# A change to a kernel

A Trainium2 kernel in raw Bass. Each change is traced through the code before it is run; then its result is given, and at the end why.

## The inputs

The reference program's inputs, by name, type and shape:

~~~text
x: float32 [2, 1024, 256]
ctx_1024: float32 [2, 64, 256]
mask_BxSxS2_bk1: bool [2, 1024, 64]
L0_attn_w_q: float32 [16, 256, 64]
L0_attn_w_k: float32 [16, 256, 64]
L0_attn_w_v: float32 [16, 256, 64]
L0_attn_w_o: float32 [1024, 256]
L0_xattn_W_kv: float32 [256, 512]
L0_xattn_b_kv: float32 [512]
L0_xattn_W_q: float32 [256, 256]
L0_xattn_b_q: float32 [256]
L0_xattn_W1: float32 [256, 1024]
L0_xattn_b1: float32 [1024]
L0_xattn_W2: float32 [1024, 256]
L0_xattn_b2: float32 [256]
L0_ffn_Wr: float32 [256, 8]
L0_ffn_br: float32 [8]
L0_ffn_W1: float32 [8, 256, 1024]
L0_ffn_b1: float32 [8, 1024]
L0_ffn_W2: float32 [8, 1024, 256]
L0_ffn_b2: float32 [8, 256]
L1_attn_W_qkv: float32 [256, 768]
L1_attn_b_qkv: float32 [768]
L1_attn_W_proj: float32 [256, 256]
L1_attn_b_proj: float32 [256]
L1_xattn_wq: float32 [256, 256]
L1_xattn_wk: float32 [256, 256]
L1_xattn_wv: float32 [256, 256]
L1_xattn_wo: float32 [256, 256]
L1_ffn_clip_x: float32 [1]
L1_ffn_clip_down: float32 [1]
L1_ffn_w_gate: float32 [704, 256]
L1_ffn_w_up: float32 [704, 256]
L1_ffn_w_down: float32 [256, 704]
~~~

## The kernel

This version passes the check below. Parts that the changes do not touch are left out, as marked.

~~~python
from contextlib import ExitStack
import concourse.bass as bass
from concourse import mybir
F32 = mybir.dt.float32
FR = mybir.dt.float32r
BF = mybir.dt.bfloat16
U8 = mybir.dt.uint8
I32 = mybir.dt.int32
ALU = mybir.AluOpType
ACT = mybir.ActivationFunctionType
AX = mybir.AxisListType
B, S, D, T = 2, 1024, 256, 2048
NT = T // 128
EPS = 1e-5
class Token:
    def __init__(self, lane):
        self.lane, self.wanted, self.value = lane, False, None
class Lane:
    def __init__(self, name, sem):
        self.name, self.sem, self.items = name, sem, []
    def do(self, fn, *need):
        t = Token(self)
        for n in need:
            if n is not None:
                n.wanted = True
        self.items.append((fn, [n for n in need if n is not None], t))
        return t
    def number(self):
        v = 0
        for _, _, t in self.items:
            if isinstance(t, DmaToken):
                continue
            if t.wanted:
                v += 1
                t.value = v
# ... lines 36 to 53 left out
    def __init__(self, sem, value):
        self.sem, self.value, self.wanted = sem, value, True
class DmaSems:
    def __init__(self, sems):
        self.sems, self.n, self.last = sems, 0, [None] * len(sems)
    def start(self, lane, out, in_, *need):
        k = self.n % len(self.sems)
        t = DmaToken(self.sems[k], 16 * (self.n // len(self.sems) + 1))
        need = [x for x in need if x is not None]
        if self.last[k] is not None:
            need.append(self.last[k])
        for x in need:
            x.wanted = True
        lane.items.append((lambda e: e.dma_start(out, in_), need, t))
        self.last[k] = t
        self.n += 1
        return t
def program(nc, A, out, upto=99):
    ctx = ExitStack()
    with ctx:
        def sem(name):
            return ctx.enter_context(nc.semaphore(name))
        PE, AC, VE, GP, SP = (Lane(n, sem(f"done_{n}")) for n in ("pe", "act", "dve", "pool", "sp"))
# ... lines 77 to 79 left out
        def sb(c, name, shape, dt=F32):
            return c.enter_context(nc.sbuf_tensor(name, shape, dt))
        PS = ctx.enter_context(nc.psum_tensor("PS", [128, 8, 512], F32))
        def mm(o, l, r, start, stop, *need, shared=False):
            return PE.do(lambda e: e.matmul(o, l, r, start=start, stop=stop, skip_group_check=shared), *need)
        def mm3(o, l, r, lo, first, last, *need, shared=False):
            (lh, ll), (rh, rl) = l, r
            mm(o, lh, rh, first, False, *need, shared=shared)
            mm(o, ll, rh, False, False, shared=shared)
            return mm(o, lh, rl, False, last, shared=shared)
        ident = sb(ctx, "ident", [128, 128])
        identb = sb(ctx, "identb", [128, 128], BF)
        X = sb(ctx, "X", [128, NT, D])
# ... lines 93 to 103 left out
        C_BK, C_BQ, C_B1, C_MB1, C_LQ, C_LK = 0, 2, 4, 12, 76, 80
        def turn(xh, xl, tile0, n, bank, tX, tfree, col0=None):
            done = []
            col0 = tile0 * 128 if col0 is None else col0
            freed = [None, None]
            for i in range(0, n, 2):
                bk = bank[(i // 2) % 2]
                fr = freed[(i // 2) % 2]
                for j in range(2):
                    for k in range(2):
                        src = X[:, tile0 + i + j, k * 128:(k + 1) * 128]
                        dst = PS[:, bk, k * 256 + j * 128:k * 256 + (j + 1) * 128]
                        t = PE.do(lambda e, dst=dst, src=src: e.transpose(dst, src, ident[:, :]),
                                  tX[i + j], t_ident, fr, tfree)
                c = col0 + i * 128
                ps = PS[:, bk, :].rearrange("p (k n) -> p k n", k=2)
                h, lo = xh[:, :, c:c + 256], xl[:, :, c:c + 256]
                a = AC.do(lambda e, h=h, ps=ps: e.activation(h, ps, ACT.Copy), t, tfree)
                v = VE.do(lambda e, h=h, lo=lo, ps=ps: e.tensor_tensor(lo, ps, h.bitcast(F32), ALU.subtract), a)
                freed[(i // 2) % 2] = v
                done += [v, v]
            return done
# ... lines 126 to 130 left out
            def chain(fn):
                def step():
                    c["t"] = VE.do(fn, c["t"])
                return step
            def stats(j, t):
                def step():
                    c["t"] = VE.do(lambda e: e.bn_stats(st_s[:, j, :], X[:, j, :]), t)
                return step
            def aggr(j):
                def step():
                    c["a"] = VE.do(lambda e: e.bn_aggr(st_a[:, j, :], st_s[:, j, :]), c["t"])
                    if j == hi - 1:
                        c["t"] = c["a"]
                return step
            def apply(j):
                def step():
                    res[j] = VE.do(lambda e: e.tensor_scalar(
                        X[:, j, :], X[:, j, :], st_a[:, j, 0:1], st_r[:, 0, j:j + 1], ALU.subtract, ALU.mult), c["t"])
                return step
# ... lines 150 to 158 left out
        def norm(tiles, tY):
            res = {}
            for step in norm_steps(tiles, tY, res):
                step()
            return [res[j] for j in tiles]
        def split(hi, lo, raw, *need):
            a = GP.do(lambda e: e.tensor_copy(hi, raw), *need)
            return GP.do(lambda e: e.tensor_tensor(lo, raw, hi.bitcast(F32), ALU.subtract), a)
        def split_v(hi, lo, raw, *need):
            a = VE.do(lambda e: e.tensor_copy(hi, raw), *need)
            return VE.do(lambda e: e.tensor_tensor(lo, raw, hi.bitcast(F32), ALU.subtract), a)
        tX = [t_x[j // 4] for j in range(NT)]
        def l0_attention(tX):
            c = ExitStack()
            xh, xl = sb(c, "a_xh", [128, 2, S], FR), sb(c, "a_xl", [128, 2, S], FR)
            V = sb(c, "a_V", [128, 8, 1024])
            Z = sb(c, "a_Z", [128, 8, S])
            QS = [[sb(c, f"a_QS{i}{j}", [128, S], FR) for j in range(2)] for i in range(2)]
            KH = [[sb(c, f"a_KH{i}{j}", [128, S], FR) for j in range(2)] for i in range(2)]
            KL = [[sb(c, f"a_KL{i}{j}", [128, S], FR) for j in range(2)] for i in range(2)]
            P = [sb(c, f"a_P{i}", [128, S]) for i in range(3)]
            PT = [sb(c, f"a_PT{i}", [128, 8, 512]) for i in range(2)]
# ... lines 181 to 192 left out
            SB = [0, 2]
            TB = 4
            ZB = 6
            wfree, wr_free = [None], [None]
            def weights(src, split=split):
                r = ld.start(SP, wr[:, :], src, wr_free[0])
                s = split(wh[:, :], wl[:, :], wr[:, :], r, wfree[0])
                wr_free[0] = s
                return s
            xfree = vfree = zfree = pfree = yfree = None
            outX = list(tX)
            for b in range(B):
# ... lines 205 to 229 left out
                def proj(p, u, w, PB, free):
# ... lines 231 to 238 left out
                    R = [slice(0, 64), slice(64, 128)]
# ... lines 240 to 353 left out
        tX = l0_attention(tX)
# ... lines 355 to 358 left out
        xh, xl = sb(ctx, "xh", [128, 2, T], FR), sb(ctx, "xl", [128, 2, T], FR)
        def add_row(tX, r, *need):
            return [GP.do(lambda e, j=j: e.tensor_tensor(X[:, j, :], X[:, j, :], rows[:, r, :], ALU.add),
                          tX[j], t_rows, *need) for j in range(NT)]
        def turned(tX, free):
            return turn(xh, xl, 0, NT, [6, 7], tX, free)
        early = ctx
# ... lines 366 to 372 left out
        def l1_prepare(old):
            ready1["wp"] = ld.start(SP, s_wp[:, :, :], A["s_wp"].rearrange("(g p) n -> p g n", p=128), old)
            ready1["bm"] = ld.start(SP, s_bm[:, :], A["s_bm"], old)
            r = ld.start(SP, s_wr[:, :], A["s_wv"], old)
            ready1["wv"] = t = split(s_vh[:, :], s_vl[:, :], s_wr[:, :], r, old)
            r = ld.start(SP, s_wr[:, :], A["s_wqk"][0], t)
            ready1["w"] = t = split(s_wh[:, :], s_wl[:, :], s_wr[:, :], r, old)
            ready1["next"] = ld.start(SP, s_wr[:, :], A["s_wqk"][1], t)
            z0 = GP.do(lambda e: e.memset(s_V1[:, :, :, 16:32], 0.0), old)
            ready1["V"] = GP.do(lambda e: e.memset(s_V1[:, :, :, 16:17], 1.0), z0)
        def l0_rest(tX):
            cm = ExitStack()
# ... lines 385 to 401 left out
            E = s_V1[:, 0:2, :, :].rearrange("p a h n -> p (a h n)").rearrange("p (j n) -> p j n", n=64)
            sm = sb(c, "c_sm", [128, 3, NT])
            kp = "(k p) n -> p k n"
            old = tX[-1]
            d = lambda o, i: ld.start(SP, o, i, old)
            t_wq = d(wq[:, :, :], A["c_wq"].rearrange(kp, p=128))
            t_wkv = d(wkv[:, :, :], A["c_wkv"].rearrange(kp, p=128))
            t_ct = d(ct[:, :, :], A["ctxT"].rearrange(kp, p=128))
            t_wr = d(wr[:, :, :], A["m_wr"].rearrange(kp, p=128))
            t_b2 = d(b2[:, :], A["m_b2"])
            s_wq = split_v(wqh[:, :, :], wql[:, :, :], wq[:, :, :], t_wq, old)
            s_wr = split_v(wrh[:, :, :], wrl[:, :, :], wr[:, :, :], t_wr, old)
            rawfree = [None, None]
            def load(W, w1, w2, used):
                a = ld.start(SP, raw1[:, :, :], w1.rearrange(kp, p=128), old, rawfree[0])
                b = ld.start(SP, raw2[:, :, :], w2.rearrange(kp, p=128), old, rawfree[1])
                rawfree[0] = split(W["w1h"][:, :, :], W["w1l"][:, :, :], raw1[:, :, :], a, old, used)
                rawfree[1] = split(W["w2h"][:, :, :], W["w2l"][:, :, :], raw2[:, :, :], b, old, used)
                return rawfree[1]
            ready = {-1: load(Ws[0], A["c_w1"], A["c_w2"], None)}
            tx = turned(tX, old)
            xb = add_row(tx, 1)
            ready[0] = load(Ws[1], A["m_w1"][0], A["m_w2"][0], None)
            for m in range(2):
                for k in range(2):
                    t = mm(PS[:, 0, m * 128:(m + 1) * 128], wkv[:, k, m * 128:(m + 1) * 128], ct[:, k, :],
                           k == 0, k == 1, t_wkv, t_ct, old)
            for m in range(2):
                tk = AC.do(lambda e, m=m: e.activation(kT[:, m, :], PS[:, 0, m * 128:(m + 1) * 128], ACT.Identity,
                                                       bias=cols[:, C_BK + m:C_BK + m + 1]), t, t_cols, old)
            for b in range(B):
# ... lines 433 to 435 left out
            for b in range(B):
                tv = VE.do(lambda e, b=b: e.tensor_tensor(v[:, b, :], PS[0:64, 1, b * 256:(b + 1) * 256],
                                                          rows[0:64, 0, :], ALU.add), t, t_rows, old)
            n, fr, tq = 0, {2: None, 3: None, 4: None}, {}
            for g in range(4):
                for m in range(2):
# ... lines 442 to 444 left out
                    for k in range(2):
                        t = mm3(PS[:, bk, :], (wqh[:, k, ms], wql[:, k, ms]), (xh[:, k, cs], xl[:, k, cs]), None,
                                k == 0, k == 1, s_wq, tx[4 * g + 3], fr[bk])
                    fr[bk] = AC.do(lambda e, m=m, cs=cs, bk=bk: e.activation(
                        qT[:, m, cs], PS[:, bk, :], ACT.Identity, bias=cols[:, C_BQ + m:C_BQ + m + 1]), t, t_cols)
                tq[g] = fr[bk]
            ta = {}
            for b in range(B):
                for j in range(8):
                    jj = 8 * b + j
                    for k in range(2):
                        t = mm(PS[:, 5, j * 64:(j + 1) * 64], qT[:, k, jj * 128:(jj + 1) * 128],
                               kT[:, k, b * 64:(b + 1) * 64], k == 0, k == 1, tq[jj // 4], tk,
                               ta.get("d0") if b else None)
                ps = PS[:, 5, :].rearrange("p (j n) -> p j n", j=8)
# ... lines 460 to 499 left out
            S_ = lambda i, h: sc[:, i, 8 * h:8 * h + 8]
            MX, LO, DM, TM, FL, SU, GG, DH = range(8)
# ... lines 502 to 515 left out
                def total(tau):
                    v(lambda e: e.tensor_tensor(dd, l, bc(tau), ALU.subtract))
                    v(lambda e: e.scalar_tensor_tensor(dd, dd, 0.0, dd, ALU.max, ALU.mult))
                    v(lambda e: e.tensor_reduce(s_(SU), dd, AX.X, ALU.add))
# ... lines 520 to 533 left out
            def turn_pair(j):
                for i in range(2):
                    for k in range(2):
                        t = PE.do(lambda e, i=i, k=k: e.transpose(
                            PS[:, 7, k * 256 + i * 128:k * 256 + (i + 1) * 128], X[:, j + i, k * 128:(k + 1) * 128],
                            ident[:, :]), tX[j + i], b7[0])
                cs = slice(j * 128, (j + 2) * 128)
                ps = PS[:, 7, :].rearrange("p (k n) -> p k n", k=2)
                a = AC.do(lambda e: e.activation(xh[:, :, cs], ps, ACT.Copy), t)
                b7[0] = VE.do(lambda e: e.tensor_tensor(xl[:, :, cs], ps, xh[:, :, cs].bitcast(F32), ALU.subtract), a)
                return b7[0]
            def norm_group(g):
                tX[4 * g:4 * g + 4] = norm(list(range(4 * g, 4 * g + 4)), [res[j] for j in range(4 * g, 4 * g + 4)])
            def turn_half(g, i):
                t = turn_pair(4 * g + 2 * i)
                for j in (4 * g + 2 * i, 4 * g + 2 * i + 1):
                    res[j] = tx[j] = t
                if i:
                    tin.update({(e, g): [t] for e in range(8)})
            def logits(g):
                for j in range(4 * g, 4 * g + 4):
                    for k in range(2):
                        cs = slice(j * 128, j * 128 + 128)
                        t = mm3(PS[:, 7, (j % 4) * 8:(j % 4) * 8 + 8], (xh[:, k, cs], xl[:, k, cs]),
                                (wrh[:, k, :], wrl[:, k, :]), None, k == 0, k == 1, tx[j], s_wr, b7[0])
                br = rows[:, 4, 0:8].unsqueeze(1).to_broadcast([128, 4, 8])
                tL0[g] = b7[0] = VE.do(lambda e: e.tensor_tensor(
                    L[:, 4 * g:4 * g + 4, :], PS[:, 7, 0:32].rearrange("p (j n) -> p j n", n=8), br, ALU.add), t)
            def gates_turn(g):
                for q in range(4):
                    t = PE.do(lambda e, q=q: e.transpose(PS[0:8, 7, q * 128:(q + 1) * 128], G[:, 4 * g + q, :],
                                                         ident[:, :]), tG[g // 2], b7[0])
                tb2[g] = b7[0] = AC.do(lambda e: e.activation(gT[:, g * 512:(g + 1) * 512], PS[0:8, 7, :], ACT.Copy), t)
            def gated_bias(g, i):
                j = 4 * g + 2 * i
                for q in range(2):
                    t = mm(PS[:, 7, q * 256:(q + 1) * 256], gT[:, (j + q) * 128:(j + q + 1) * 128], b2[:, :], True, True,
                           tb2[g], t_b2, b7[0])
                b7[0] = VE.do(lambda e: e.tensor_tensor(
                    X[:, j:j + 2, :], PS[:, 7, :].rearrange("p (q n) -> p q n", q=2), X[:, j:j + 2, :], ALU.add),
                    t, res[j], res[j + 1])
                res[j] = res[j + 1] = b7[0]
# ... lines 576 to 589 left out
            def pump(k):
                for _ in range(k):
                    if pumps:
                        h, fn = pumps.pop(0)
                        if h != state["h"]:
                            state["h"], state["t"] = h, tL0[2 * h + 1]
                        state["t"] = VE.do(fn, state["t"], tL0[2 * h])
                        if not pumps or pumps[0][0] != h:
                            tG[h] = state["t"]
            def start_pumps(h):
                pumps.extend((h, fn) for fn in entmax(h))
# ... lines 601 to 608 left out
            def next_weights(e):
                ready[e + 2] = load(Ws[(e + 1) % 2], A["m_w1"][e + 2], A["m_w2"][e + 2], used[e])
# ... lines 611 to 678 left out
        MAGIC = 12582912.0
        IR = [128] * 5 + [64]
        f_w = [sb(ctx, "f_w0", [128, 6, D])]
        f_ws = sb(ctx, "f_ws", [128, 3, 14])
        f_q, f_loads = [None] * 14, {}
        def f_load(i, old):
            d = lambda o, i_: ld.start(SP, o, i_, old)
            if i < 2:
                n = ("f_wg", "f_wu")[i]
                a = d(f_w[i][:, 0:5, :], A[n][0:640, :].rearrange("(a p) n -> p a n", p=128))
                b = d(f_w[i][0:64, 5, :], A[n][640:704, :])
                f_loads.update({6 * i + r: a if r < 5 else b for r in range(6)})
            else:
                a = d(f_w[2][:, :, :], A["f_wd"].rearrange("(a p) n -> p a n", p=128))
                f_loads.update({12: a, 13: a})
        def f_round_steps(ks, eng, old):
            steps, c = [], {}
            for k in ks:
                i, r = divmod(k, 6)
                n = IR[r] if k < 12 else 128
                ap = f_w[i][0:n, r, :]
                mx, sc, iv = (f_ws[0:n, q, k:k + 1] for q in range(3))
                def a(ap=ap, mx=mx, k=k):
                    c["t"] = VE.do(lambda e: e.tensor_reduce(mx, ap, AX.X, ALU.max, apply_absolute_value=True),
                                   old, f_loads[k])
                def b(mx=mx, sc=sc):
                    c["t"] = VE.do(lambda e: e.tensor_scalar(sc, mx, 1.0 / 127.0, None, ALU.mult), c["t"])
                def d(sc=sc, iv=iv):
                    c["t"] = VE.do(lambda e: e.reciprocal(iv, sc), c["t"])
                def g(ap=ap, iv=iv, k=k):
                    t = eng.do(lambda e: e.tensor_scalar(ap, ap, iv, 127.0, ALU.mult, ALU.min), c["t"])
                    f_q[k] = eng.do(lambda e: e.tensor_scalar(ap, ap, -128.0, MAGIC, ALU.max, ALU.add), t)
                steps += [a, b, d, g]
            return steps
        def l1_attention(tX, tx):
            c = ExitStack()
            wr, wh, wl, wp, Bm, V1 = s_wr, s_wh, s_wl, s_wp, s_bm, s_V1
            TQK = [[[sb(c, f"s_T{i}{q}{h}", [128, S], FR) for h in range(2)] for q in range(2)] for i in range(2)]
            R = 4
# ... lines 718 to 720 left out
            P = [sb(c, f"s_P{i}", [128, S]) for i in range(3)]
# ... lines 722 to 729 left out
            def weights(g):
                t = split(wh[:, :], wl[:, :], wr[:, :], loaded[0], wfree[0])
                loaded[0] = ld.start(SP, wr[:, :], A["s_wqk"][(g + 1) % 4], t)
                return t
            xb = add_row(tx, 3)
            NB, TBK, ZB, MB = [0, 1], [2, 4], 6, 7
            bfree = {0: tX[11], 1: tX[11], 2: old, 4: old, 6: old, 7: old}
            wvh, wvl = (x[:, :].rearrange("p (k n) -> p k n", k=2) for x in (s_vh, s_vl))
            def values(b, kt, bk, free):
                cs = slice(b * S + kt * 128, b * S + kt * 128 + 128)
                for k in range(2):
                    t = mm3(PS[:, bk, 0:256], (xh[:, k, cs], xl[:, k, cs]), (wvh[:, k, :], wvl[:, k, :]), None,
                            k == 0, k == 1, ready1["wv"], bfree[bk], tx[8 * b + 7])
                bfree[bk] = VE.do(lambda e, kt=kt, bk=bk: e.tensor_tensor(
                    V1[:, kt, :, 0:16], PS[:, bk, 0:256].rearrange("p (h n) -> p h n", h=16),
                    rows[:, 2, :].rearrange("p (h n) -> p h n", h=16), ALU.add), t, free, z1)
                return bfree[bk]
# ... lines 747 to 766 left out
            def gather(h):
                g, j = h // 4, h % 4
                rs = slice(32 * j, 32 * j + 32)
                i = h % R
                res = []
                for qd in range(4):
                    q, k = TQK[g % 2][0][qd // 2], TQK[g % 2][1][qd % 2]
                    ds = slice(32 * qd, 32 * qd + 32)
                    for o, s_ in ((Qs[i], q), (Ks[i], k)):
                        res.append(mv.start(SP, o[ds, :].bitcast(F32), s_[rs, :].bitcast(F32), tstage[g], qfree.get(h - R)))
                tbuf[g % 2] = (tbuf[g % 2] if j else []) + res
                return res
# ... lines 779 to 781 left out
            NH = 32
# ... lines 783 to 792 left out
            def sums(b, g, bk):
                for j in range(8):
                    t = mm(PS[:, bk, 4 * j:4 * j + 4], Zs[b][:, g, j * 128:(j + 1) * 128], Bm[:, 16:128:32], True, True,
                           t_bm, bfree[bk], zdone[16 * b + 4 * g + 3])
                r = rc[:, ng[0] % 2, :]
                bfree[bk] = zn[(b, g)] = VE.do(lambda e: e.reciprocal(r, PS[:, bk, 0:32]), t, tsp.get(1))
                ng[0] += 1
            def spread(b, g, bk):
                i = ng[0] - 1
                for half in range(2):
                    r = rc[:, i % 2, 16 * half:16 * half + 16]
                    tsp[half] = AC.do(lambda e, half=half, r=r: e.activation(
                        rx[half][:, :].rearrange("p (h n) -> p h n", n=32),
                        r.unsqueeze(2).to_broadcast([128, 16, 32]), ACT.Copy), zn[(b, g)], rexp.get(half))
            def scale(b, g, half, bk):
                for j in range(4):
                    t = mm(PS[:, bk, j * 128:(j + 1) * 128], rx[half][:, j * 128:(j + 1) * 128], ident[:, :],
                           True, True, tsp[half], bfree[bk])
                rexp[half] = t
                z = Zs[b][:, g, half * 512:half * 512 + 512]
                bfree[bk] = zdone[("n", b)] = VE.do(lambda e: e.tensor_tensor(z, z, PS[:, bk, :], ALU.mult), t)
            def project(b, j, bk):
                jj = 8 * b + j
                for g in range(4):
                    t = mm(PS[:, bk, 0:256], Zs[b][:, g, j * 128:(j + 1) * 128], wp[:, g, :], g == 0, g == 3,
                           zdone[("n", b)], t_wp, bfree[bk])
                bfree[bk] = outX[jj] = VE.do(lambda e: e.tensor_tensor(X[:, jj, :], PS[:, bk, 0:256], X[:, jj, :],
                                                                       ALU.add), t, xb[jj])
            def norm4(j, bk):
                slow.extend(norm_steps(list(range(j, j + 4)), outX[j:j + 4], outX))
            def finish(b, g):
                pieces.extend([(sums, b, g), (spread, b, g), (scale, b, g, 0), (scale, b, g, 1)])
                if g == 3:
                    for q in range(2):
                        pieces.extend([(project, b, j) for j in range(4 * q, 4 * q + 4)])
                        pieces.append((norm4, 8 * b + 4 * q))
            def pv(h, kt):
# ... lines 830 to 833 left out
                if kt == 7:
# ... lines 835 to 839 left out
                    tz[h] = a
                    zdone[h] = a
            LAG_M, LAG_S, LAG_P = 9, 13, 15
            for x in range(8 * NH + LAG_P):
                n, i = divmod(x, 8)
                def natural(half, x=x, n=n, i=i):
                    z = 2 * x + half
                    t = mm(PS[:, half, :], Qs[n % R][:, i * 128:(i + 1) * 128],
                           Ks[n % R][:, half * 512:half * 512 + 512], True, True, tN.get(z - 2), bfree[half],
                           *got[n])
                    tN[z] = VE.do(lambda e: e.tensor_reduce(
                        nm2[:, n % 2, i, half:half + 1], PS[:, half, :], AX.X, ALU.max, negate=True), t,
                        tred.get(n - 2))
                    if z % 16 == 15:
                        tred[n] = VE.do(lambda e: e.tensor_reduce(nm[:, n % 2, :], nm2[:, n % 2, :, :], AX.X,
                                                                  ALU.min), tN[z], tnm.get(n - 2))
                if x == 8:
                    f_load(0, old)
                if x == 40:
                    slow.extend(f_round_steps(range(6), GP, old))
                if n < NH:
                    if i == 0 and n % 4 == 0 and n // 4 + 1 < 8:
                        wn = weights(n // 4 + 1)
                    natural(0)
                h, i = divmod(x - LAG_M, 8)
                if i == 0 and 0 <= h < NH:
                    t = PE.do(lambda e, h=h: e.transpose(PS[0:8, MB, 0:128], nm[:, h % 2, :], ident[:, :]),
                              tred[h], bfree[MB])
                    tnm[h] = t
# ... lines 869 to 874 left out
                    trow[h] = [mv.start(SP, q[r:r + 1, :].bitcast(F32), m_[:, h % 2, :].bitcast(F32), v,
                                        tN[16 * h + 15]) for r, m_ in ((16, mh), (80, ml))]
                w_ = x - LAG_S
                if 0 <= w_ < 8 * NH:
                    h, kt = divmod(w_, 8)
                    bk = TBK[w_ % 2]
                    for half in range(2):
                        t = mm(PS[:, bk + half, :], Ks[h % R][:, kt * 128:(kt + 1) * 128],
                               Qs[h % R][:, half * 512:half * 512 + 512], True, True, tE.get((divmod(w_ - 2, 8))),
                               bfree[bk], *trow[h])
                    tE[(h, kt)] = AC.do(lambda e, bk=bk, w_=w_: e.activation(
                        P[w_ % 3][:, :].rearrange("p (a n) -> p a n", a=2), PS[:, bk:bk + 2, :], ACT.Exp, scale=0.25),
                        t, tPV.get(divmod(w_ - 3, 8)), old)
                    if kt == 7:
                        qfree[h] = t
                        if h + R < NH:
                            got[h + R] = gather(h + R)
                if x < 8 * NH:
                    natural(1)
                y = x - LAG_P
                if 0 <= y < 8 * NH:
                    pv(*divmod(y, 8))
                    if y // 8 == 15:
# ... lines 898 to 903 left out
                for _ in range(2):
                    if slow:
                        slow.pop(0)()
                n, i = divmod(x, 8)
                if i in (2, 6) and n % 4 < 2 and n // 4 + 1 < 8:
                    t = proj(n // 4 + 1, 2 * (n % 4) + (i == 6), wn)
                    if n % 4 == 1 and i == 6:
                        wfree[0] = t
            bfree[ZB] = zdone[2 * 16 - 1]
            for i, p in enumerate(pieces):
                p[0](*p[1:], (MB, ZB)[i % 2])
                while slow:
                    slow.pop(0)()
            c.close()
            return outX
        def l1_cross(tX):
            c = ExitStack()
            raw = {n: sb(c, f"x_{n}", [128, 2, D]) for n in ("wq", "wk", "wv", "wo")}
            wqh, wql = sb(c, "x_wqh", [128, 2, D], FR), sb(c, "x_wql", [128, 2, D], FR)
            ct = sb(c, "x_ct", [128, 2, 128])
            kT = sb(c, "x_kT", [128, 2, 128])
            hm = sb(c, "x_hm", [128, 8])
            Kh = [[sb(c, f"x_Kh{b}{m}", [128, 512], FR) for m in range(2)] for b in range(2)]
            Kl = [[sb(c, f"x_Kl{b}{m}", [128, 512], FR) for m in range(2)] for b in range(2)]
            Vb = [sb(c, f"x_V{b}", [128, 8, 32]) for b in range(2)]
            mk = sb(c, "x_mk", [128, NT, 64], U8)
            cap = sb(c, "x_cap", [128, NT, 64])
            qh, ql = xh, xl
            NE = 6
            E = [sb(c, f"x_E{i}", [128, 1024]) for i in range(NE)]
            Kf = E[0][:, 0:512].rearrange("p (h n) -> p h n", n=64)
            PT = [sb(c, f"x_PT{i}", [128, 8, 512]) for i in range(2)]
            sm = sb(c, "x_sm", [128, 3, 16])
            rd = sb(c, "x_rd", [128, 2, 3, 16])
            zT = [s_V1[:, 2 * i:2 * i + 2, :, :].rearrange("p a h n -> p a (h n)") for i in range(2)]
            old = tX[-1]
            kp = "(k p) n -> p k n"
            d = lambda o, i: ld.start(SP, o, i, old)
            tw = {n: d(raw[n][:, :, :], A[f"x_{n}"].rearrange(kp, p=128)) for n in raw}
            t_ct = d(ct[:, :, :], A["ctxT"].rearrange(kp, p=128))
            t_hm = d(hm[:, :], A["x_hm"])
            t_mk = d(mk[:, :, :], A["x_mask"].rearrange("(j p) n -> p j n", p=128))
            s_wq = split(wqh[:, :, :], wql[:, :, :], raw["wq"][:, :, :], tw["wq"], old)
            a = GP.do(lambda e: e.tensor_scalar(cap[:, :, :], mk[:, :, :], 0.0, 3e38, ALU.is_equal, ALU.mult), t_mk, old)
            t_cap = GP.do(lambda e: e.tensor_scalar(cap[:, :, :], cap[:, :, :], -1e10, None, ALU.add), a)
            tx = turned(tX, old)
            for m in range(2):
                for k in range(2):
                    t = mm(PS[:, 0, m * 128:(m + 1) * 128], raw["wk"][:, k, m * 128:(m + 1) * 128], ct[:, k, :],
                           k == 0, k == 1, tw["wk"], t_ct, old)
            tk = VE.do(lambda e: e.tensor_copy(kT[:, :, :], PS[:, 0, 0:256].rearrange("p (m n) -> p m n", m=2)), t, old)
            for b in range(B):
                for m in range(2):
                    a = VE.do(lambda e, b=b, m=m: e.tensor_tensor(
                        Kf[:, :, :], kT[:, m, b * 64:(b + 1) * 64].unsqueeze(1).to_broadcast([128, 8, 64]),
                        hm[:, :].unsqueeze(2).to_broadcast([128, 8, 64]), ALU.mult), tk, t_hm, old)
                    tk = split_v(Kh[b][m][:, :], Kl[b][m][:, :], E[0][:, 0:512], a)
            tv = old
            f = old
            for b in range(B):
                a = VE.do(lambda e, b=b: e.memset(Vb[b][:, :, :], 0.0), old)
                for r in range(2):
                    for k in range(2):
                        t = mm(PS[64 * r:64 * r + 64, 1, 0:256], ct[:, k, b * 64:(b + 1) * 64], raw["wv"][:, k, :],
                               k == 0, k == 1, tw["wv"], t_ct, f)
                for r in range(2):
# ... lines 970 to 972 left out
            tv = f
            fr, tq = {}, {}
            for g in range(4):
                cs = slice(g * 512, g * 512 + 512)
                bks = [4 + 2 * (g % 2) + m for m in range(2)]
                for m, bk in enumerate(bks):
                    ms = slice(m * 128, m * 128 + 128)
                    for k in range(2):
                        t = mm3(PS[:, bk, :], (wqh[:, k, ms], wql[:, k, ms]), (xh[:, k, cs], xl[:, k, cs]), None,
                                k == 0, k == 1, s_wq, tx[4 * g + 3], fr.get(bk))
                for m, bk in enumerate(bks):
                    a = AC.do(lambda e, m=m, cs=cs, bk=bk: e.activation(
                        qh[:, m, cs], PS[:, bk, :], ACT.Copy, scale=0.25), t)
                    fr[bk] = VE.do(lambda e, m=m, cs=cs, bk=bk: e.scalar_tensor_tensor(
                        ql[:, m, cs], PS[:, bk, :], 0.25, qh[:, m, cs].bitcast(F32), ALU.mult, ALU.subtract), a)
                tq[g] = fr[bks[1]]
            fw = {2: old, 3: old}
            def f_turn(n, bk, free):
                i, r = divmod(n, 6)
                w = IR[r]
                for k in range(2):
                    if i < 2:
# ... lines 995 to 1011 left out
            f_load(2, old)
            sfree = {0: f, 1: fw[3]}
            tf = {4: fr[4], 5: fr[5]}
            bo = [fr[6], fr[7]]
            tT, ex, tPVz, res, o_r, tsub, tev, tn, tzT = {}, {}, {}, {}, {}, {}, {}, {}, {}
            def scores(j):
                b = j // 8
                s0 = 2 * (j % 2)
                cs = slice(j * 128, j * 128 + 128)
                for m in range(2):
                    t = mm3(PS[:, s0 + m, :], (qh[:, m, cs], ql[:, m, cs]), (Kh[b][m][:, :], Kl[b][m][:, :]), None,
                            True, True, tq[j // 4], tk, sfree[j % 2])
                e3 = E[j % NE][:, :].rearrange("p (h n) -> p h n", h=16)
                ps = PS[:, s0:s0 + 2, :].rearrange("p a (h n) -> p (a h) n", n=64)
                cp = cap[:, j, :].unsqueeze(1).to_broadcast([128, 16, 64])
                sfree[j % 2] = VE.do(lambda e: e.tensor_tensor(e3, ps, cp, ALU.min), t, t_cap, tT.get(j - NE))
                t = VE.do(lambda e: e.tensor_reduce(sm[:, j % 3, :], e3, AX.X, ALU.max), sfree[j % 2], tsub.get(j - 3))
                mx = sm[:, j % 3, :].unsqueeze(2).to_broadcast([128, 16, 64])
                tsub[j] = GP.do(lambda e: e.tensor_tensor(e3, e3, mx, ALU.subtract), t)
            def exps(j):
                ex[j] = AC.do(lambda e: e.activation(E[j % NE][:, :], E[j % NE][:, :], ACT.Exp), tsub[j])
            def normalize(j):
                e3 = E[j % NE][:, :].rearrange("p (h n) -> p h n", h=16)
                rb = rd[:, 1, j % 3, :].unsqueeze(2).to_broadcast([128, 16, 64])
                t = VE.do(lambda e: e.tensor_reduce(rd[:, 0, j % 3, :], e3, AX.X, ALU.add), ex[j], tn.get(j - 3))
                t = VE.do(lambda e: e.reciprocal(rd[:, 1, j % 3, :], rd[:, 0, j % 3, :]), t)
                tn[j] = (GP if j % 2 else VE).do(lambda e: e.tensor_tensor(e3, e3, rb, ALU.mult), t)
            def transposes(j):
                g, q = divmod(j, 4)
                for p in range(8):
                    t = PE.do(lambda e, p=p: e.transpose(PS[:, 4 + p // 4, (p % 4) * 128:(p % 4 + 1) * 128],
                                                         E[j % NE][:, p * 128:(p + 1) * 128], ident[:, :]),
                              tn[j], tf[4 + p // 4])
                    if p % 4 == 3:
                        tf[4 + p // 4] = AC.do(lambda e, k=p // 4: e.activation(
                            PT[g % 2][:, 4 * k:4 * k + 4, q * 128:q * 128 + 128],
                            PS[:, 4 + k, :].rearrange("p (a n) -> p a n", a=4), ACT.Copy), t, tPVz.get(g - 2))
                tT[j] = t
                tev[j] = tf[5]
            def weigh(j):
                if j % 4 != 3:
                    return
                g = j // 4
                for m in range(2):
                    for p in range(4):
                        t = mm(PS[32 * p:32 * p + 32, 6 + m, :], Vb[g // 2][:, 4 * m + p, :], PT[g % 2][:, 4 * m + p, :],
                               True, True, tev[j], tv, bo[m])
                    tPVz[g] = t
                    tzT[g] = AC.do(lambda e, m=m: e.activation(zT[g % 2][:, m, :], PS[:, 6 + m, :], ACT.Copy),
                                   t, o_r.get(4 * g - 5))
                    bo[m] = tzT[g]
            def project(j):
                if j % 2 == 0:
                    return
                for i in (j - 1, j):
                    bk = 6 + i % 2
                    for k in range(2):
                        t = mm(PS[:, bk, 0:256], zT[(i // 4) % 2][:, k, (i % 4) * 128:(i % 4 + 1) * 128],
                               raw["wo"][:, k, :], k == 0, k == 1, tzT[i // 4], tw["wo"], bo[i % 2])
                    o_r[i] = t
                    bo[i % 2] = res[i] = VE.do(lambda e, i=i, bk=bk: e.tensor_tensor(
                        X[:, i, :], PS[:, bk, 0:256], X[:, i, :], ALU.add), t, tx[i])
            slow, quiet, outX = [], f_round_steps(range(6, 14), VE, old), {}
            def abs_max(j):
                f_amax[j] = VE.do(lambda e: e.tensor_reduce(f_am[:, j:j + 1], X[:, j, :], AX.X, ALU.max,
                                                            apply_absolute_value=True), outX[j])
# ... lines 1078 to 1101 left out
        def l1_mlp(tX):
            c = ExitStack()
            old = tX[-1]
            wT, dT, ws, tq = f_wT, f_dT, f_ws, f_q
            sg = sb(c, "f_sg", [128, 12])
            dg = sb(c, "f_dg", [128, 2, 128])
            sd = sb(c, "f_sd", [128, D])
            cl = sb(c, "f_cl", [128, 2])
            s4 = sb(c, "f_s4", [128, 2])
            am = f_am
            s1 = sb(c, "f_s1", [128, 12])
            xq = sb(c, "f_xq", [128, 2, T], BF)
            Xr = [sb(c, f"f_Xr{i}", [128, D]) for i in range(3)]
            H = sb(c, "f_H", [128, 6, T])
# ... lines 1116 to 1120 left out
            a = AC.do(lambda e: e.activation(s4[:, :], cl[:, :], ACT.Exp, scale=-1.0), t_cl, old)
            a = VE.do(lambda e: e.tensor_scalar(s4[:, :], s4[:, :], 1.0, 127.0, ALU.add, ALU.mult), a)
            t_s4 = VE.do(lambda e: e.reciprocal(s4[:, :], s4[:, :]), a)
            t_wT, t_dT = f_turned[1], f_turned[2]
            for k in range(2):
                t = VE.do(lambda e, k=k: e.tensor_scalar(dg[:, k, :], ident[:, :], ws[:, 1, 12 + k:13 + k], None, ALU.mult),
                          tq[12 + k])
                t = mm(PS[:, 2, k * 128:(k + 1) * 128], ones[:, :], dg[:, k, :], True, True, t, old, t_ones)
            t_sd = VE.do(lambda e: e.tensor_copy(sd[:, :], PS[:, 2, 0:256]), t, old)
            def scale_of(amax, which, *need):
                o = 4 * which
                t = VE.do(lambda e: e.tensor_reduce(s1[:, o:o + 1], amax, AX.X, ALU.max), *need)
                t = GP.do(lambda e: e.partition_all_reduce(s1[:, o + 1:o + 2], s1[:, o:o + 1], 128,
                                                           bass.bass_isa.ReduceOp.max), t)
                t = VE.do(lambda e: e.tensor_tensor(s1[:, o + 2:o + 3], s1[:, o + 1:o + 2], s4[:, which:which + 1],
                                                    ALU.mult), t, t_s4)
                return VE.do(lambda e: e.reciprocal(s1[:, o + 3:o + 4], s1[:, o + 2:o + 3]), t)
            t = f_amax[NT - 1]
            t_sx = scale_of(am[:, 0:NT], 0, t)
            for r in range(12):
                w = IR[r % 6]
                t_sg = VE.do(lambda e, r=r, w=w: e.tensor_scalar(sg[0:w, r:r + 1], ws[0:w, 1, r:r + 1], s1[0:w, 2:3], None,
                                                                 ALU.mult), t_sx, tq[r])
            xf, xr = {3: t, 4: t}, {}
            f3 = {3: old, 4: old}
            tx = []
            for j in range(NT):
                r = j % 3
                t = VE.do(lambda e, j=j, r=r: e.tensor_scalar(Xr[r][:, :], X[:, j, :], s1[:, 3:4], 127.0, ALU.mult, ALU.min),
                          t_sx, xr.get(j - 3))
                t = VE.do(lambda e, r=r: e.tensor_scalar(Xr[r][:, :], Xr[r][:, :], -128.0, MAGIC, ALU.max, ALU.add), t)
                bk = 3 + (j // 2) % 2
                for k in range(2):
# ... lines 1154 to 1157 left out
                if j % 2:
                    f3[bk] = AC.do(lambda e, j=j, bk=bk: e.activation(
                        xq[:, :, (j - 1) * 128:(j + 1) * 128], PS[:, bk, :].rearrange("p (k n) -> p k n", k=2), ACT.Copy,
                        bias=-MAGIC), u)
                    tx += [f3[bk], f3[bk]]
            n = 0
            ts, tH = {}, {}
            t_am = VE.do(lambda e: e.memset(am[:, 16:40], 0.0), t_sx)
            def maximum(n):
                g, r = divmod(n, 6)
                w, cs = IR[r], slice(g * 512, g * 512 + 512)
                return VE.do(lambda e: e.tensor_reduce(am[0:w, 16 + n:17 + n], H[0:w, r, cs], AX.X, ALU.max,
                                                       apply_absolute_value=True), tH[n], t_am)
            gf = {0: old, 1: t_sd, 2: t_sd, 3: f3[3], 4: f3[4], 5: old, 6: old, 7: old}
            for g in range(4):
                for r in range(6):
                    w = IR[r]
                    cs = slice(g * 512, g * 512 + 512)
                    b0 = 2 * (n % 4)
# ... lines 1177 to 1188 left out
                    else:
                        t = AC.do(lambda e, up=up, h=h, scale=scale: e.activation(h, up, ACT.Copy, scale=scale), t)
                        gf[b0] = gf[b0 + 1] = t
                        tH[n] = GP.do(lambda e, n=n, w=w, h=h: e.tensor_tensor(h, h, sil[n % 2][0:w, :], ALU.mult), t)
                    if n:
                        maximum(n - 1)
# ... lines 1195 to 1198 left out
            for g in range(4):
                for r in (0, 2, 3, 4, 5, 1):
                    w, cs = IR[r], slice(g * 512, g * 512 + 512)
                    eng = GP if r == 1 else VE
                    t = eng.do(lambda e, w=w, r=r, cs=cs: e.tensor_scalar(H[0:w, r, cs], H[0:w, r, cs], s1[0:w, 7:8], 127.0,
                                                                         ALU.mult, ALU.min), t_sh)
                    t = eng.do(lambda e, w=w, r=r, cs=cs: e.tensor_scalar(H[0:w, r, cs], H[0:w, r, cs], -128.0, MAGIC,
                                                                         ALU.max, ALU.add), t)
                    th[g] = AC.do(lambda e, w=w, r=r, cs=cs: e.activation(Hq[0:w, r, cs], H[0:w, r, cs], ACT.Copy,
                                                                          bias=-MAGIC), t)
            t_sdh = VE.do(lambda e: e.tensor_scalar(sd[:, :], sd[:, :], s1[:, 6:7], None, ALU.mult), t_sh, t_sd)
            outX = []
            res, yf, yr = {}, {0: gf[0], 1: gf[2], 2: gf[4], 3: gf[6]}, {}
            for j in range(NT):
                bk = 2 * (j % 4)
                for r in range(6):
                    w = IR[r]
                    t = mm(PS[:, bk, 0:256], Hq[0:w, r, j * 128:(j + 1) * 128], dT[0:w, r, :], r == 0, r == 5,
                           th[j // 4], t_dT, yf[j % 4])
                yf[j % 4] = VE.do(lambda e, j=j, bk=bk: e.tensor_tensor(yt[j % 2][:, :], PS[:, bk, 0:256], sd[:, :],
                                                                       ALU.mult), t, t_sdh)
                res[j] = VE.do(lambda e, j=j: e.tensor_tensor(X[:, j, :], X[:, j, :], yt[j % 2][:, :], ALU.add), yf[j % 4])
                if j % 4 == 3:
                    outX += norm(list(range(j - 3, j + 1)), [res[i] for i in range(j - 3, j + 1)])
            c.close()
            return outX
        if upto >= 3:
            tX = l1_attention(tX, tx)
        f_w += [sb(ctx, "f_w1", [128, 6, D]), sb(ctx, "f_wd", [128, 2, 704])]
        f_wT = [sb(ctx, f"f_wT{i}", [128, 2, 704], BF) for i in range(2)]
        f_dT = sb(ctx, "f_dT", [128, 6, D], BF)
        f_am = sb(ctx, "f_am", [128, 40])
        f_turned, f_amax = {}, {}
        if upto >= 4:
            tX = l1_cross(tX)
        if upto >= 5:
            tX = l1_mlp(tX)
        ov = out.rearrange("(t p) d -> p t d", p=128)
        last = [st.start(SP, ov[:, 4 * g:4 * g + 4, :], X[:, 4 * g:4 * g + 4, :], *tX[4 * g:4 * g + 4]) for g in range(4)]
        for lane in (PE, AC, VE, GP, SP):
            lane.number()
        block = ctx.enter_context(nc.Block())
        @block.tensor
        def _(e):
            PE.play(e)
        @block.scalar
        def _(e):
            AC.play(e)
        @block.vector
        def _(e):
            VE.play(e)
        @block.gpsimd
        def _(e):
            GP.play(e)
        @block.sync
        def _(e):
            SP.play(e)
            for t in last:
                e.wait_ge(t.sem, t.value)
def layouts(i):
# ... lines 1259 to 1262 left out
    def rows(w):
        return w.reshape(2, 128, -1).transpose(1, 0, 2).reshape(128, -1)
# ... lines 1265 to 1285 left out
    W = i["L1_attn_W_qkv"]
    def spread(w):
        return np.concatenate([w.reshape(-1, 16, 16), np.zeros((w.shape[0], 16, 16), np.float32)], axis=2).reshape(-1, 512)
# ... lines 1289 to 1302 left out
def kernel(**inputs):
# ... lines 1304 to 1309 left out
    for name, a in layouts({k: _np.asarray(v) for k, v in inputs.items()}).items():
        a = _np.ascontiguousarray(a)
        arrays[f"in_{name}"] = a
        args[name] = nc.dram_tensor(f"in_{name}", a.shape, _mybir.dt.from_np(a.dtype), kind="ExternalInput").ap()
    out = nc.dram_tensor("out_0", (T, D), _mybir.dt.float32, kind="ExternalOutput").ap()
# ... lines 1315 to 1318 left out
~~~

## The check

Each version is built for the chip and then run in the instruction-level simulator with its race detector on. The run must end, and the outputs must be finite and agree with the reference within bounds. A version can fail by a data race, a semaphore race, a deadlock, NaN or inf, wrong values, a read of memory that it has not written, or a refusal by the build. The simulator fills memory that was never written with NaN and refuses most reads of bytes that still belong to an earlier tile.

## Change 1, to the kernel above

~~~diff
--- before.py
+++ after.py
@@ -409,6 +409,7 @@
             t_ct = d(ct[:, :, :], A["ctxT"].rearrange(kp, p=128))
             t_wr = d(wr[:, :, :], A["m_wr"].rearrange(kp, p=128))
             t_b2 = d(b2[:, :], A["m_b2"])
+            tx = turned(tX, old)
             s_wq = split_v(wqh[:, :, :], wql[:, :, :], wq[:, :, :], t_wq, old)
             s_wr = split_v(wrh[:, :, :], wrl[:, :, :], wr[:, :, :], t_wr, old)
             rawfree = [None, None]
@@ -419,7 +420,6 @@
                 rawfree[1] = split(W["w2h"][:, :, :], W["w2l"][:, :, :], raw2[:, :, :], b, old, used)
                 return rawfree[1]
             ready = {-1: load(Ws[0], A["c_w1"], A["c_w2"], None)}
-            tx = turned(tX, old)
             xb = add_row(tx, 1)
             ready[0] = load(Ws[1], A["m_w1"][0], A["m_w2"][0], None)
             for m in range(2):
@@ -855,8 +855,9 @@
                                                                   ALU.min), tN[z], tnm.get(n - 2))
                 if x == 8:
                     f_load(0, old)
+                    t_ws = GP.do(lambda e: e.memset(f_ws[:, :, :], 0.0), old)
                 if x == 40:
-                    slow.extend(f_round_steps(range(6), GP, old))
+                    slow.extend(f_round_steps(range(6), GP, t_ws))
                 if n < NH:
                     if i == 0 and n % 4 == 0 and n // 4 + 1 < 8:
                         wn = weights(n // 4 + 1)
@@ -910,13 +911,15 @@
                     if n % 4 == 1 and i == 6:
                         wfree[0] = t
             bfree[ZB] = zdone[2 * 16 - 1]
+            tx = turn(xh, xl, 0, 8, [0, 1], [outX[j] for j in range(8)], tN[16 * NH - 1])
             for i, p in enumerate(pieces):
                 p[0](*p[1:], (MB, ZB)[i % 2])
                 while slow:
                     slow.pop(0)()
+            tx += turn(xh, xl, 8, 8, [2, 3], [outX[j] for j in range(8, 16)], zdone[2 * 16 - 1])
             c.close()
-            return outX
-        def l1_cross(tX):
+            return outX, tx
+        def l1_cross(tX, tx):
             c = ExitStack()
             raw = {n: sb(c, f"x_{n}", [128, 2, D]) for n in ("wq", "wk", "wv", "wo")}
             wqh, wql = sb(c, "x_wqh", [128, 2, D], FR), sb(c, "x_wql", [128, 2, D], FR)
@@ -944,20 +947,21 @@
             t_hm = d(hm[:, :], A["x_hm"])
             t_mk = d(mk[:, :, :], A["x_mask"].rearrange("(j p) n -> p j n", p=128))
             s_wq = split(wqh[:, :, :], wql[:, :, :], raw["wq"][:, :, :], tw["wq"], old)
-            a = GP.do(lambda e: e.tensor_scalar(cap[:, :, :], mk[:, :, :], 0.0, 3e38, ALU.is_equal, ALU.mult), t_mk, old)
-            t_cap = GP.do(lambda e: e.tensor_scalar(cap[:, :, :], cap[:, :, :], -1e10, None, ALU.add), a)
-            tx = turned(tX, old)
             for m in range(2):
                 for k in range(2):
                     t = mm(PS[:, 0, m * 128:(m + 1) * 128], raw["wk"][:, k, m * 128:(m + 1) * 128], ct[:, k, :],
                            k == 0, k == 1, tw["wk"], t_ct, old)
             tk = VE.do(lambda e: e.tensor_copy(kT[:, :, :], PS[:, 0, 0:256].rearrange("p (m n) -> p m n", m=2)), t, old)
+            tk = [tk, tk]
             for b in range(B):
                 for m in range(2):
-                    a = VE.do(lambda e, b=b, m=m: e.tensor_tensor(
+                    a = GP.do(lambda e, b=b, m=m: e.tensor_tensor(
                         Kf[:, :, :], kT[:, m, b * 64:(b + 1) * 64].unsqueeze(1).to_broadcast([128, 8, 64]),
-                        hm[:, :].unsqueeze(2).to_broadcast([128, 8, 64]), ALU.mult), tk, t_hm, old)
-                    tk = split_v(Kh[b][m][:, :], Kl[b][m][:, :], E[0][:, 0:512], a)
+                        hm[:, :].unsqueeze(2).to_broadcast([128, 8, 64]), ALU.mult), tk[0], tk[b], t_hm, old)
+                    tk[b] = split(Kh[b][m][:, :], Kl[b][m][:, :], E[0][:, 0:512], a)
+                if b == 0:
+                    a = GP.do(lambda e: e.tensor_scalar(cap[:, :, :], mk[:, :, :], 0.0, 3e38, ALU.is_equal, ALU.mult), t_mk, old)
+                    t_cap = GP.do(lambda e: e.tensor_scalar(cap[:, :, :], cap[:, :, :], -1e10, None, ALU.add), a)
             tv = old
             f = old
             for b in range(B):
@@ -1020,11 +1024,11 @@
                 cs = slice(j * 128, j * 128 + 128)
                 for m in range(2):
                     t = mm3(PS[:, s0 + m, :], (qh[:, m, cs], ql[:, m, cs]), (Kh[b][m][:, :], Kl[b][m][:, :]), None,
-                            True, True, tq[j // 4], tk, sfree[j % 2])
+                            True, True, tq[j // 4], tk[b], sfree[j % 2])
                 e3 = E[j % NE][:, :].rearrange("p (h n) -> p h n", h=16)
                 ps = PS[:, s0:s0 + 2, :].rearrange("p a (h n) -> p (a h) n", n=64)
                 cp = cap[:, j, :].unsqueeze(1).to_broadcast([128, 16, 64])
-                sfree[j % 2] = VE.do(lambda e: e.tensor_tensor(e3, ps, cp, ALU.min), t, t_cap, tT.get(j - NE))
+                sfree[j % 2] = VE.do(lambda e: e.tensor_tensor(e3, ps, cp, ALU.min), t, t_cap, tk[1], tT.get(j - NE))
                 t = VE.do(lambda e: e.tensor_reduce(sm[:, j % 3, :], e3, AX.X, ALU.max), sfree[j % 2], tsub.get(j - 3))
                 mx = sm[:, j % 3, :].unsqueeze(2).to_broadcast([128, 16, 64])
                 tsub[j] = GP.do(lambda e: e.tensor_tensor(e3, e3, mx, ALU.subtract), t)
@@ -1137,10 +1141,7 @@
                 return VE.do(lambda e: e.reciprocal(s1[:, o + 3:o + 4], s1[:, o + 2:o + 3]), t)
             t = f_amax[NT - 1]
             t_sx = scale_of(am[:, 0:NT], 0, t)
-            for r in range(12):
-                w = IR[r % 6]
-                t_sg = VE.do(lambda e, r=r, w=w: e.tensor_scalar(sg[0:w, r:r + 1], ws[0:w, 1, r:r + 1], s1[0:w, 2:3], None,
-                                                                 ALU.mult), t_sx, tq[r])
+            t_sg = VE.do(lambda e: e.tensor_scalar(sg[:, :], ws[:, 1, 0:12], s1[:, 2:3], None, ALU.mult), t_sx, *tq[0:12])
             xf, xr = {3: t, 4: t}, {}
             f3 = {3: old, 4: old}
             tx = []
@@ -1223,14 +1224,14 @@
             c.close()
             return outX
         if upto >= 3:
-            tX = l1_attention(tX, tx)
+            tX, tx = l1_attention(tX, tx)
         f_w += [sb(ctx, "f_w1", [128, 6, D]), sb(ctx, "f_wd", [128, 2, 704])]
         f_wT = [sb(ctx, f"f_wT{i}", [128, 2, 704], BF) for i in range(2)]
         f_dT = sb(ctx, "f_dT", [128, 6, D], BF)
         f_am = sb(ctx, "f_am", [128, 40])
         f_turned, f_amax = {}, {}
         if upto >= 4:
-            tX = l1_cross(tX)
+            tX = l1_cross(tX, tx)
         if upto >= 5:
             tX = l1_mlp(tX)
         ov = out.rearrange("(t p) d -> p t d", p=128)
~~~

### Trace

1. The diff, hunk by hunk.
   - a: in `l0_rest`, `tx = turned(tX, old)` moves above the two `split_v` calls (banks 6, 7, `xh`, `xl`).
   - b: at `x == 8` a GP memset zeroes `f_ws`, giving `t_ws`. `f_round_steps(range(6), GP, ...)` now waits on it.
   - c: `l1_attention` transposes tiles 0..7 through banks 0, 1 before the trailing pieces, and tiles 8..15 through banks 2, 3 after them. It returns `tx`.
   - d: `l1_cross` loses its `turned`. The `Kf` products and splits go from VE to GP, `tk` becomes a two-element list, and the `cap` ops sit between b=0 and b=1.
   - e: `scores` waits on `tk[b]`, and its VE min also waits on `tk[1]`.
   - f: in `l1_mlp` twelve small multiplies become one over `sg[:, :]`, waiting on `*tq[0:12]`.
   - g: the call sites pass `tx` on.

2. Hunk a. `load` issues only on SP and GP, so the PE and AC order does not change. On VE the turn's subtracts now precede `s_wq` and `s_wr`. Do those subtracts wait on something behind the splits? They need AC's copy, which needs PE transposes, which need `tX`, `t_ident` and `old`. None depends on `s_wq`, so there is no cycle.

3. Hunk b, bytes and order. `f_ws` is `[128, 3, 14]` fp32 in SBUF, so a GP memset is legal. It waits on `old`, as does the `f_load(0, old)` DMA issued at the same point into a neighbouring new buffer. Step `a` for k=0..5 waits on `t_ws` and `f_loads[k]`, so the VE writes of `mx`, `sc`, `iv` follow the memset. The later `f_round_steps(range(6, 14), VE, old)` does not name `t_ws`. VE already waited for it in the k=0 step, and the VectorE queue is strict FIFO in the Trainium skill, so columns 6..13 also follow the memset. `t_ws` is bound at x=8, before x=40.

4. Hunk f. `ws[:, 1, 0:12]` now reads partitions 64..127 of columns 5 and 11, where `n = IR[5] = 64` leaves those rows unwritten by the rounding. Are they NaN? The memset of hunk b covers all 128 partitions of all 14 columns, so they read 0. The waits `t_sx` and all twelve `f_q` tokens replace the per-column ones. `f_q[k]` follows `sc` through `c["t"]`. `s1[:, 2:3]` is written on 128 partitions by `scale_of`. Finite and ordered.

5. Hunk c, first turn. `tN[16 * NH - 1]` is `tN[511]`. `z = 2 * x + half` peaks at 2*255+1 = 511 since `natural` runs for x < 256, so the key exists. It is the VE max over bank 1. Bank 0's last reader, `tN[510]`, is earlier on VE. Trips i = 0, 2, 4, 6 use banks 0, 1, 0, 1, and trips 4 and 6 wait on `freed`. The pieces running alongside use only 7 and 6.

6. `xh` in the first turn. Earlier readers in `l1_attention` are `values` and projection matmuls, all issued before on PE. AC writes `xh` after waiting for a later PE transpose, and matmuls complete in program order per the Trainium skill. VE's `xl` write waits on AC. The `tx` parameter is rebound, but needs such as `tx[8 * b + 7]` are evaluated when `values` is called, before the rebinding.

7. Are `outX[0..7]` final there? `norm4` puts steps in `slow`, and the apply step replaces `outX[j]`. If batch 0's pieces were still queued, tiles would be transposed too early. Batch 0's last head is 15, so its pv ends at y=127, x=142, leaving about 128 more trips. Two `slow` steps run per trip. The lines that pop `pieces` inside the loop (898 to 903) are left out, and so is `finish`'s caller. The printed lines do not show a failure, and the count leaves ample room for 16 + 10 = 26 pieces. This remains the one unconfirmed point.

8. Second turn, banks 2, 3, free = `zdone[31]`. The last exp on banks 2 and 3 is w_=254, bank `TBK[0]`. `zdone[31]` follows the pv of head 31, whose P tiles come from exp 255, later on AC. Bank free. Lengths: 8 + 8 = 16 tokens, `tx[15]` being the last subtract. Columns start at `tile0 * 128` = 1024. Correct.

9. Do later users of banks 0..3 wait for these reads? Bank 0 in `l1_cross` is written by the `wk` matmul after `old` = `outX[15]`, a VE op emitted after the first turn's subtracts, each of which waited on AC. Bank 1 first waits on `f = old`, likewise. Banks 2, 3 have `fw = {2: old, 3: old}`, and here `old` precedes the second turn's subtracts, so is there a race? Every call to `f_turn` must come after its definition, which stands below the q loop. In that loop PE waits on `tx[4 * g + 3]`, at g=3 `tx[15]`, the last subtract on bank 3, with bank 2's before it on VE. Any transpose or score written to 2, 3 follows that wait on PE. Closed.

10. Removing `turned` took away PE waits on banks 6, 7. The q loop at g=1 uses 6, 7 with `fr.get(bk)` None. The pieces' readers of 6 and 7 (`sums`, `scale`, `project`) are all VE, before `outX[15]`. PE waited on `old` in the `wk` matmul. Banks 4, 5 at g=0: their last reader is exp 255, which PE waited for through pv.

11. Hunk d by hand. `tk = [VE, VE]`. b=0 m=0 waits on `tk[0]` (kT written), writes `Kf`, and the split sets `tk[0]` to a GP token. m=1 waits on that before overwriting `Kf`. b=1 m=0 waits on `tk[0]` (batch 0's last split) and the VE token. m=1 waits on `tk[1]`. Every write of `Kf` follows its last read, and every GP read of a GP result has a wait. Operands `kT`, `hm`, `E[0]`, `Kh`, `Kl` are all SBUF, so GP is legal. `split` on GP already writes float32r elsewhere.

12. `cap` moved: `a` still waits on `t_mk, old`, and `t_cap` follows `a`. It is bound at b=0, before `scores`. The Vb loop rebinds `a` itself.

13. Hunk e. scores(0) overwrites `E[0]`, which is `Kf`, while batch 1's split may run. The VE min waits on `tk[1]`, batch 1's last GP split, and `tk[0]` precedes it on GP with explicit waits. `Kh[b]` needs `tk[b]`: b=0 `tk[0]`, b=1 `tk[1]`. GP waits on VE's `kT` copy, VE on PE, PE on loads and `old`. No circle with `tsub`, which is later on GP.

14. `project` still waits on `tx[i]`, so X is not overwritten before its transposition. SBUF growth is nil: no buffer is added.

15. Weighing: no fault was met. The riskiest new access is PE's later writes to banks 2 and 3 under a free token older than the second turn; it is closed by `tx[4 * g + 3]` at g=3. The unseen popping of batch 0's pieces carries the remaining risk. The forecast is a pass.

Verdict before the run: it passes the check (chance of passing: 83 in 100).

### Result

The version passed the check.

## Why change 1 passed

A near version failed with a data race:

~~~text
PsumBankConflict: PSUM bank conflict (core 0): DVE READ(PS) and the earlier PE WRITE(PS) both use PSUM bank 6, partitions 0-31, and nothing orders them: the earlier instruction is PE instruction #13124 and engine DVE is only synchronized with PE instructions through #13116.
Prior Instruction I-15994 :  PE Matmult out=[dt.float32@PS_set+3456:[[4096, 128], [1, 128]]] in=[dt.float32@ident_set:[[128, 128], [1, 128]], dt.float32@X_set+2432:[[4096, 128], [1, 128]]] start_tensor_calc=True stop_tensor_calc=True is_transpose=True tile_size=(128, 128) tile_position=(0, 0)  update:S[done_pe]++1
[cut]
~~~

From that version to this one:

~~~diff
--- before.py
+++ after.py
@@ -410,4 +410,5 @@
             t_wr = d(wr[:, :, :], A["m_wr"].rearrange(kp, p=128))
             t_b2 = d(b2[:, :], A["m_b2"])
+            tx = turned(tX, old)
             s_wq = split_v(wqh[:, :, :], wql[:, :, :], wq[:, :, :], t_wq, old)
             s_wr = split_v(wrh[:, :, :], wrl[:, :, :], wr[:, :, :], t_wr, old)
@@ -420,5 +421,4 @@
                 return rawfree[1]
             ready = {-1: load(Ws[0], A["c_w1"], A["c_w2"], None)}
-            tx = turned(tX, old)
             xb = add_row(tx, 1)
             ready[0] = load(Ws[1], A["m_w1"][0], A["m_w2"][0], None)
@@ -917,4 +917,5 @@
                 while slow:
                     slow.pop(0)()
+            tx += turn(xh, xl, 8, 8, [2, 3], [outX[j] for j in range(8, 16)], zdone[2 * 16 - 1])
             c.close()
             return outX, tx
@@ -947,5 +948,4 @@
             t_mk = d(mk[:, :, :], A["x_mask"].rearrange("(j p) n -> p j n", p=128))
             s_wq = split(wqh[:, :, :], wql[:, :, :], raw["wq"][:, :, :], tw["wq"], old)
-            tx = tx + turn(xh, xl, 8, 8, [6, 7], tX[8:16], None)
             for m in range(2):
                 for k in range(2):
~~~

The easiest break is the second turn's choice of PSUM bank. It is issued on PE right after the last pieces, whose VE reads of banks 6 and 7 may still be pending. The passing line uses other banks: `turn(xh, xl, 8, 8, [2, 3], ..., zdone[2 * 16 - 1])`. The pieces get only `(MB, ZB)`, 7 and 6. The last exp on banks 2 and 3 (w_ = 254) precedes `zdone[31]` if, as expected, that token is a later ScalarE one (its lines are left out).

The near version used `[6, 7]` with `None`. Decoded, the PE write is `PS_set+3456` = 6·512 + 384, bank 6, and `X_set+2432` = 9·256 + 128, tile 9, k = 1. That is the fourth transpose of the first pair, which waits only for `t_ident`, `tX[8]` and `tX[9]`. Those norm results are emitted before `project` of tiles 12 to 15. Counting back from #13124: four transposes, then four matmuls of `project` 15, leave #13116 as the last matmul of `project` 14. So the VE read is likely the add of `project` 14, in bank 6. PE never waited for it.

The rule is in the message and the Trainium skill's PSUM page: two engines on one bank and quadrant need an order.

The trace in hindsight. The forecast was right. Steps 5 and 8 decided it: pieces use only banks 7 and 6, and the second turn takes banks 2 and 3 behind `zdone[31]`. Step 15 named later PE writes to banks 2 and 3 as the riskiest access; the near run points to the second turn's own first writes, which step 8 had closed. Recounted: 271 trips, x = 142 for head 15, 128 trips after it, 26 pieces, `tN[511]`. Step 7 rested on the left-out popping of `pieces`, step 8 on the left-out token in `pv`, step 3 on the left-out `old`. The pass settles step 7's doubt for the simulator only; no chip run is shown.

To carry over. When a turn's transposes are moved next to other PSUM work and their free token is changed or dropped, list the last VE or ScalarE reader of each bank they write and check that a wait on PE covers it. A wait on the source tiles' tokens does not cover readers emitted later.
